# A change to a kernel

A Trainium2 kernel in raw Bass. Each change is traced through the code before it is run; then its result is given, and at the end why.

## The inputs

From the reference program:

~~~python
kernel_name = 'mk_hybrid_d1_jaxref_r8_59cd37'
~~~

The reference program's inputs, by name, type and shape:

~~~text
L0_attn_a_resid: float32 [16, 256, 128]
L0_attn_a_norm_w: float32 [128]
L0_attn_a_skip_w: float32 [256, 128]
L0_attn_a_in_w: float32 [256, 128]
L0_attn_a_conv_w: float32 [256, 1, 4]
L0_attn_a_conv_b: float32 [256]
L0_attn_a_wd1: float32 [64, 256]
L0_attn_a_wd2: float32 [256, 64]
L0_attn_a_wd2_b: float32 [256]
L0_attn_a_wb: float32 [16, 256]
L0_attn_a_wc: float32 [16, 256]
L0_attn_a_A_log: float32 [256, 16]
L0_attn_a_W_D: float32 [256]
L0_attn_a_out_w: float32 [128, 256]
L0_attn_b_W: float32 [400, 128]
L0_ffn_wqkv: float32 [2, 128, 1536]
L0_ffn_q_scale: float32 [2, 64]
L0_ffn_k_scale: float32 [2, 64]
L0_ffn_wo: float32 [2, 512, 128]
L0_ffn_ln_g: float32 [2, 128]
L0_ffn_ln_b: float32 [2, 128]
L0_ffn_w1: float32 [2, 128, 682]
L0_ffn_b1: float32 [2, 682]
L0_ffn_w2: float32 [2, 341, 128]
L0_ffn_b2: float32 [2, 128]
~~~

## The kernel

This version passes the check below. Parts that the changes do not touch are left out, as marked.

~~~python
from contextlib import ExitStack
import concourse.bass as bass
from concourse import mybir
P = 128
F32 = mybir.dt.float32
BF16 = mybir.dt.bfloat16
ALU = mybir.AluOpType
ACT = mybir.ActivationFunctionType
AX = mybir.AxisListType
NSEQ, L, D = 16, 256, 128
T = L // P
E, NS, DD, CONV = 256, 16, 64, 4
EC = E // P
GN = 2
NG = NS // GN
H, DH, W = 8, 64, 64
INNER = H * DH
HID = int(D * 4 * 2 / 3)
HC = (HID + P - 1) // P
HR = [min(P, HID - c * P) for c in range(HC)]
PH, PS = 16, 8
PG = PH // 4
LN_EPS = 1e-5
AHEAD = 2
LN_PARTS = 2
LN_PART = NSEQ // LN_PARTS
CALLS = 2
class Stream:
    def __init__(self, sem, steps):
        self.sem, self.steps = sem, steps
        self.index = {s: n for n, s in enumerate(steps)}
        assert len(self.index) == len(steps)
        self.at = 0
        self.credit = AHEAD * len(steps)
    def __call__(self, i, step):
        return (i + (AHEAD - 1)) * len(self.steps) + (self.index[step] + 1)
    def all(self, i):
        return (i + AHEAD) * len(self.steps)
    def done(self, step):
        assert self.steps[self.at % len(self.steps)] == step, (self.steps[self.at % len(self.steps)], step)
        self.at += 1
        return self.sem, 1
class Stages:
    def __init__(self, new_sem, name, order, stages):
        self.order = order.split()
        self.stage = {s: n for n, st in enumerate(stages) for s in st.split()}
        self.streams = [Stream(new_sem(f"{name}_{n}"), mine) if mine else None for n, mine in
                        enumerate([[s for s in self.order if self.stage[s] == n] for n in range(len(stages))])]
    def at(self, i, step):
        stream = self.streams[self.stage[step]]
        return stream.sem, stream(i, step)
    def done(self, step):
        return self.streams[self.stage[step]].done(step)
def run_windows(eng, stages, step, count):
    n = 1 + max(stages.stage.values())
    def window(k, parity, live):
        for s in stages.order:
            lag = stages.stage[s]
            if lag in live:
                step(s, k - lag, (parity - lag) % 2)
    odd = (count - n + 1) % 2
    for k in range(1, n + odd):
        window(k, k % 2, range(min(k, n)))
    with eng.Fori(0, (count - n + 1) // 2) as p:
        for b in range(2):
            window(2 * p + (n + odd + b), (n + odd + b) % 2, range(n))
    for k in range(count + 1, count + n):
        window(k, k % 2, range(k - count, n))
F_STAGES = [
# ... lines 70 to 74 left out
F_ORDER = {
# ... lines 76 to 80 left out
    "pool": "rn0 vv rv qb0 rn1 qb1 zb"}
P_STAGES = [
    "zc xT xTe g abs min exp ln lg cum hg hi r1 mid mid2 lo hgT he v vc q0 qc0 q1 qc1 k0 kc0 k1 kc1",
    "bc00 e00 s00 ab00 u00 m00 rm00 p00 pT00 pe00 o00 bc01 e01 s01 ab01 u01 m01 rm01 p01 pT01 pe01 o01 "
    "bc02 e02 s02 ab02 u02 m02 rm02 p02 pT02 pe02 o02 bc03 e03 s03 ab03 u03 m03 rm03 p03 pT03 pe03 o03 "
    "bc10 e10 s10 ab10 u10 m10 rm10 p10 pT10 pe10 o10 bc11 e11 s11 ab11 u11 m11 rm11 p11 pT11 pe11 o11 "
    "bc12 e12 s12 ab12 u12 m12 rm12 p12 pT12 pe12 o12 bc13 e13 s13 ab13 u13 m13 rm13 p13 pT13 pe13 o13 rn "
    "y x"]
P_ORDER = {
    "dve": "zc u00 m00 rm00 u01 m01 u02 m02 rm01 pe00 min u03 rm02 pe01 m03 lg cum rm03 hg hi u10 pe02 m10 he "
        "rm10 u11 vc r1 pe03 m11 rm11 u12 m12 pe10 u13 rm12 pe11 m13 mid mid2 rm13 pe12 kc0 pe13 lo kc1 rn y",
    "pe": "bc00 s00 xT bc01 s01 bc02 g s02 bc03 s03 bc10 pT00 s10 o00 pT01 s11 o01 pT02 hgT bc11 s12 pT03 v "
        "bc12 s13 o02 o03 pT10 bc13 q0 pT11 o10 q1 pT12 o11 k0 pT13 o12 k1 o13",
    "act": "e00 ab00 e01 xTe ab01 e02 p00 ab02 abs e03 ab03 p01 exp ln ab10 p02 e10 ab11 p03 e11 ab12 e12 p10 "
        "ab13 p11 e13 qc0 p12 qc1 p13",
    "pool": "x"}
M_STAGES = [
    "sq me rr xr xT xTe xe pad skip gate cv0 cv1 cv2 cv3 xs u bc ue hi r1 mid mid2 lo z abs exp ln pos "
    "delta xx dx",
    "bc0 a0 c0 bx0 h0 hc0 y0 bc1 a1 c1 bx1 h1 hc1 y1 bc2 a2 c2 bx2 h2 hc2 y2 bc3 a3 c3 bx3 h3 hc3 y3 bc4 "
    "a4 c4 bx4 h4 hc4 y4 bc5 a5 c5 bx5 h5 hc5 y5 bc6 a6 c6 bx6 h6 hc6 y6 bc7 a7 c7 bx7 h7 hc7 y7 ys yg "
    "out x"]
M_ORDER = {
# ... lines 104 to 108 left out
def run_layers(eng, stages, step, count):
    n = 1 + max(stages.stage.values())
    assert n == 3 and count % 2 == 0
    def window(k, parity, live, layer_of):
        for s in stages.order:
            lag = stages.stage[s]
            if lag in live:
                layer = layer_of(lag)
                step(s, layer, k - lag - layer * count, (parity - lag) % 2)
    for k in (1, 2):
        window(k, k % 2, range(k), lambda lag: 0)
    for layer in range(2):
        with eng.Fori(0, (count - 2) // 2) as p:
            for b in (1, 0):
                window(2 * p + (layer * count + 4 - b), b, range(n), lambda lag: layer)
        if layer == 0:
            for k in (count + 1, count + 2):
                window(k, k % 2, range(n), lambda lag: int(k - lag > count))
    for k in (2 * count + 1, 2 * count + 2):
        window(k, k % 2, range(k - 2 * count, n), lambda lag: 1)
def build(nc, ins, out):
    with ExitStack() as ctx:
        def sb(name, shape, dt=F32):
            return ctx.enter_context(nc.sbuf_tensor(name, shape, dt))
        m_ctx = ExitStack()
        def m_sb(name, shape, dt=F32):
            return m_ctx.enter_context(nc.sbuf_tensor(name, shape, dt))
        def sem(name):
            return ctx.enter_context(nc.semaphore(name))
        bank = [ctx.enter_context(nc.psum_tensor(f"bank{n}", [P, 512], F32)) for n in range(2)]
        pair = [ctx.enter_context(nc.psum_tensor(f"pair{n}", [P, 1024], F32)) for n in range(3)]
        X = sb("X", [P, NSEQ, L])
        Z = sb("Z", [P, NSEQ, L])
        ident = sb("ident", [P, P])
# ... lines 143 to 159 left out
        const_set = sem("const_set")
# ... lines 161 to 189 left out
        f_last_loaded = sem("f_last_loaded")
        f_table = sem("f_table")
        zeroed = sem("zeroed")
        x_done = sem("x_done")
        pw = dict(wqk=sb("p_wqk", [P, 2, PG, P]), wv=sb("p_wv", [P, D]), wg=sb("p_wg", [P, PH]))
        consts += [(t[:], "p_" + n) for n, t in pw.items()]
        p_v = sb("p_v", [P, 2, T, PH, PS + 1])
        p_g3 = sb("p_g3", [96, 2, L], BF16)
        m_sq = m_sb("m_sq", [P, T, P])
        m_ss = m_sb("m_ss", [P, T])
        m_rr = m_sb("m_rr", [P, T])
        m_xr = m_sb("m_xr", [P, T, P])
        m_xT = m_sb("m_xT", [P, L])
# ... lines 203 to 250 left out
        p_qT = sb("p_qT", [P, 2, PH, L])
        p_kT = sb("p_kT", [P, 2, PG, L])
# ... lines 253 to 257 left out
        p_a = sb("p_a", [P, 2, 4, L])
        p_s = sb("p_s", [P, 2, 4, L])
        p_m = sb("p_m", [P, 2, 4])
        p_rm = sb("p_rm", [P, 2, 4])
        p_p = sb("p_p", [P, 2, 4, L])
        p_pT = sb("p_pT", [P, 2, 8, P])
        p_rn = sb("p_rn", [P, T, PH])
        p_y = sb("p_y", [P, T, PH, PS])
        pe_p, act_p, dve_p, pool_p = (Stages(sem, "p_" + e, P_ORDER[e], P_STAGES) for e in ("pe", "act", "dve", "pool"))
        def credit(eng, *streams):
            for s in streams:
                for t in s.streams if isinstance(s, Stages) else [s]:
                    if t:
                        eng.sem_inc(t.sem, t.credit)
        def half(t, k):
            return t[:, 512 * k:512 * k + 512]
# ... lines 274 to 279 left out
        def m_bcast(g, k):
            return half(pair[1 + g % 2], k).rearrange("p (n l) -> p n l", n=GN)
        def seq(t, i):
            return t[:, i - 1, :]
        def tiles(ap):
            return ap.rearrange("p (t d) -> p t d", t=T)
        def m_before(stages, i, step, g, back):
            return stages.at(i if g >= back else i - 1, f"{step}{(g - back) % NG}")
        M_LAST = NG - 1
        def m_pe(pe, s, i, b):
            k, g = s.rstrip("0123456789"), int("0" + s[len(s.rstrip("0123456789")):])
            if s == "xT":
                pe.wait_ge(*dve_m.at(i, "xr"))
                pe.wait_ge(*dve_m.at(i - 1, "lo"))
                for t in range(T):
                    mm = nc.tensor.transpose(m_xT_ps[:, t * P:t * P + P], m_xr[:, t, :], ident[:])
            elif s == "xe" or s == "skip":
                pe.wait_ge(*act_m.at(i, "xTe"))
                pe.wait_ge(*(dve_m.at(i - 1, "pos") if s == "xe" else act_m.at(i - 1, "gate")))
                o, w = (m_xe_ps, mw["in_w"]) if s == "xe" else (m_sk_ps, mw["skip_w"])
                for c in range(EC):
# ... lines 301 to 311 left out
            elif k == "bc":
                pe.wait_ge(*dve_m.at(i, "lo"))
                pe.wait_ge(*m_before(dve_m, i, "bx", g, 2))
                pe.wait_ge(*m_before(act_m, i, "c", g, 2))
# ... lines 316 to 333 left out
        def m_act(act, s, i, b, z_at):
            k, g = s.rstrip("0123456789"), int("0" + s[len(s.rstrip("0123456789")):])
            if s == "sq":
                act.wait_ge(*pool_m.at(i - 1, "rr"))
                for t in range(T):
                    op = nc.scalar.activation(m_sq[:, t, :], tiles(seq(Z, z_at))[:, t, :], ACT.Square,
                                              accum_out=m_ss[:, t:t + 1])
            elif s == "xTe":
                act.wait_ge(*pe_m.at(i, "xT"))
                op = nc.scalar.activation(m_xT[:], m_xT_ps, ACT.Copy, scale=mw["norm_w"][:])
            elif s == "pad":
                act.wait_ge(*pe_m.at(i, "xe"))
                act.wait_ge(*dve_m.at(i - 1, "cv3"))
                op = nc.scalar.activation(m_pad[:, :, CONV - 1:], m_xe_ps, ACT.Copy)
            elif s == "gate":
                act.wait_ge(*pe_m.at(i, "skip"))
                act.wait_ge(*dve_m.at(i - 2, "yg"))
                op = nc.scalar.activation(m_gate[:, b], m_sk_ps, ACT.Silu)
            elif s == "xs":
                act.wait_ge(*dve_m.at(i, "cv3"))
                act.wait_ge(*dve_m.at(i - 2, "ys"))
                op = nc.scalar.activation(m_xs[:, b], m_xc[:, 1], ACT.Silu)
            elif s == "abs":
                act.wait_ge(*pe_m.at(i, "z"))
                for c in range(EC):
                    op = nc.scalar.activation(m_t[:, 0, c, :], m_xe_ps[:, c, :], ACT.Abs, bias=mw["wd2_b"][:, c:c + 1])
            elif s == "exp":
                act.wait_ge(*act_m.at(i, "abs"))
                op = nc.scalar.activation(m_t[:, 1], m_t[:, 0], ACT.Exp, scale=-1.0)
            elif s == "ln":
                act.wait_ge(*act_m.at(i, "exp"))
                act.wait_ge(*dve_m.at(i - 1, "delta"))
                op = nc.scalar.activation(m_t[:, 2], m_t[:, 1], ACT.Ln, bias=ones[:, 0:1])
            elif k == "a":
                act.wait_ge(const_set, 13)
                act.wait_ge(*dve_m.at(i, "delta"))
                act.wait_ge(*m_before(dve_m, i, "h", g, 2))
                for n in range(GN):
                    for c in range(EC):
                        op = nc.scalar.activation(m_a[:, g % 2, n, c, 1:L], m_delta[:, b, c, 1:L], ACT.Exp,
                                                  scale=m_A[:, c, g * GN + n:g * GN + n + 1])
            elif k == "c":
                act.wait_ge(*pe_m.at(i, f"bc{g}"))
                act.wait_ge(*m_before(pool_m, i, "hc", g, 2))
                op = nc.scalar.activation(m_c[:, g % 2], m_bcast(g, 1), ACT.Copy)
            op.then_inc(*act_m.done(s))
        def m_dve(dve, s, i, b, z_at):
            k, g = s.rstrip("0123456789"), int("0" + s[len(s.rstrip("0123456789")):])
            if s == "xr":
                dve.wait_ge(*pool_m.at(i, "rr"))
                dve.wait_ge(*pe_m.at(i - 1, "xT"))
                for t in range(T):
                    op = nc.vector.tensor_scalar(m_xr[:, t, :], tiles(seq(Z, z_at))[:, t, :], m_rr[:, t:t + 1],
# ... lines 387 to 408 left out
            elif s == "r1":
                dve.wait_ge(*dve_m.at(i, "hi"))
                op = nc.vector.tensor_tensor(m_r[:, 0], m_bc_ps, m_bc[0:32, b], ALU.subtract)
            elif s == "mid":
                dve.wait_ge(*dve_m.at(i, "r1"))
                op = nc.vector.tensor_copy(m_mid[:], m_r[:, 0])
            elif s == "mid2":
                dve.wait_ge(*dve_m.at(i, "r1"))
                op = nc.vector.tensor_copy(m_bc[32:64, b], m_r[:, 0])
            elif s == "lo":
                dve.wait_ge(*dve_m.at(i, "mid"))
                op = nc.vector.tensor_tensor(m_bc[64:96, b], m_r[:, 0], m_mid[:], ALU.subtract)
            elif s == "pos":
                dve.wait_ge(*act_m.at(i, "abs"))
                for c in range(EC):
                    op = nc.vector.tensor_scalar(m_pos[:, c, :], m_xe_ps[:, c, :], mw["wd2_b"][:, c:c + 1], 0.0,
                                                 ALU.add, ALU.max)
            elif s == "delta":
                dve.wait_ge(*dve_m.at(i, "pos"))
                dve.wait_ge(*act_m.at(i, "ln"))
                dve.wait_ge(*act_m.at(i - 2, f"a{M_LAST}"))
                op = nc.vector.tensor_tensor(m_delta[:, b], m_pos[:], m_t[:, 2], ALU.add)
# ... lines 431 to 457 left out
        def m_pool(pool, s, i, b, z_at):
            k, g = s.rstrip("0123456789"), int("0" + s[len(s.rstrip("0123456789")):])
            if s == "me":
                pool.wait_ge(*act_m.at(i, "sq"))
                pool.wait_ge(*dve_m.at(i - 1, "xr"))
                op = nc.gpsimd.tensor_tensor(m_rr[:], m_ss[:], eps_sum[:], ALU.add)
            elif s == "rr":
                pool.wait_ge(*pool_m.at(i, "me"))
                op = nc.gpsimd.tensor_tensor(m_rr[:], m_rr[:], mhalf[:, 0:T], ALU.pow)
            elif s == "xx":
                pool.wait_ge(*dve_m.at(i - 2, "x"))
                op = nc.gpsimd.tensor_tensor(m_xx[:, b], seq(X, z_at), seq(Z, z_at), ALU.add)
            elif s == "dx":
                pool.wait_ge(*dve_m.at(i, "delta"))
                pool.wait_ge(*dve_m.at(i - 2, f"bx{M_LAST}"))
                op = nc.gpsimd.tensor_tensor(m_dx[:, b], m_delta[:, b], m_xs[:, b], ALU.mult)
            elif k == "hc":
                pool.wait_ge(*dve_m.at(i, f"h{g}"))
                pool.wait_ge(*act_m.at(i, f"c{g}"))
                pool.wait_ge(*m_before(pe_m, i, "y", g, 2))
                for n in range(GN):
                    op = nc.gpsimd.tensor_tensor(m_hc[:, g % 2, n], m_h[:, g % 2, n],
                                                 m_c[:, g % 2, n].unsqueeze(1).broadcast_to([P, EC, L]), ALU.mult)
            op.then_inc(*pool_m.done(s))
        def ln_dve(dve, k, ready):
            dve.wait_ge(*ready)
            for i in range(NSEQ):
                for t in range(T):
                    op = nc.vector.bn_stats(lst[:, i, t, :], tiles(X[:, i, :])[:, t, :])
                op.then_inc(ln_stats, 1)
            for half_ in range(LN_PARTS):
                dve.wait_ge(ln_stats, k * NSEQ + (half_ + 1) * LN_PART)
                for i in range(half_ * LN_PART, (half_ + 1) * LN_PART):
                    for t in range(T):
                        op = nc.vector.bn_aggr(lmv[:, i, t, :], lst[:, i, t, :])
                op.then_inc(ln_moments, 1)
            for half_ in range(LN_PARTS):
                q = slice(half_ * LN_PART, (half_ + 1) * LN_PART)
                x, z = (v[:, q, :].rearrange("p i (t d) -> p (i t) d", t=T) for v in (X, Z))
                wide = [P, LN_PART * T, D]
                dve.wait_ge(ln_moments, k * LN_PARTS + half_ + 1)
                nc.vector.tensor_tensor(z, x, lmv[:, q, :, 0].rearrange("p i t -> p (i t)").unsqueeze(2)
                                        .broadcast_to(wide), ALU.subtract).then_inc(ln_centred, 1)
                dve.wait_ge(ln_centred, k * LN_PARTS + half_ + 1)
                dve.wait_ge(ln_rstd, k * LN_PARTS + half_ + 1)
                nc.vector.tensor_tensor(z, z, lrs[:, q, :].rearrange("p i t -> p (i t)").unsqueeze(2)
                                        .broadcast_to(wide), ALU.mult).then_inc(ln_z, LN_PART)
        def ln_pool(pool, k):
            for half_ in range(LN_PARTS):
                q = slice(half_ * LN_PART, (half_ + 1) * LN_PART)
                pool.wait_ge(ln_moments, k * LN_PARTS + half_ + 1)
                nc.gpsimd.tensor_tensor(lve[:, q, :], lmv[:, q, :, 1], eps[:].rearrange("p (i t) -> p i t", t=T),
                                        ALU.add).then_inc(ln_var, 1)
                pool.wait_ge(ln_var, k * LN_PARTS + half_ + 1)
                nc.gpsimd.tensor_tensor(lrs[:, q, :].rearrange("p i t -> p (i t)"),
                                        lve[:, q, :].rearrange("p i t -> p (i t)"),
                                        mhalf[:, 0:LN_PART * T], ALU.pow).then_inc(ln_rstd, 1)
        QK = pair[0][:].rearrange("p (x h d) -> p (x h) d", x=2, h=H)
        SC = pair[1][:].rearrange("p (j k) -> p j k", j=4)
        PT_PS = half(pair[2], 0)
        O_PS = half(pair[2], 1)
        KEYS = [(0, P), (P - W, L)]
        def slot(h):
            return (h % 2) * 2 + (h // 2) % 2
        def part_before(t, g):
            return (f"{t}{g - 1}" if g else f"{t - 1}1", 0) if (t, g) != (0, 0) else ("11", 1)
# ... lines 524 to 627 left out
        def f_act(act, s, i, b):
            k, a = s.rstrip("0123456789"), [int(x) for x in s[len(s.rstrip("0123456789")):]]
            if k == "sq":
                t, = a
                act.wait_ge(*pe_f.at(i, f"qk{t}"))
                act.wait_ge(*(dve_f.at(i, "ss0") if t else dve_f.at(i - 1, "ss1")))
                op = nc.scalar.activation(f_sq[:], pair[0][:], ACT.Square)
            elif k == "ve":
                t, = a
                act.wait_ge(*pe_f.at(i, f"v{t}"))
                act.wait_ge(*pe_f.at(i - 2, "o11"))
                op = nc.scalar.activation(f_v[:, b, t, :, 0:DH], bank[0][:].rearrange("p (h d) -> p h d", h=H), ACT.Copy)
            elif k == "Te":
                t, x = a
                act.wait_ge(*pe_f.at(i, f"T{t}{x}"))
                act.wait_ge(*pe_f.at(i - 2, "s11"))
                T_PS = bank[0][:].rearrange("p (c k) -> p c k", c=4)
                if x:
                    op = nc.scalar.activation(f_kT[:, b, :, t * P:t * P + P], T_PS, ACT.Copy)
                else:
                    for e in range(2):
                        r = slice(DH * e, DH * e + DH)
                        op = nc.scalar.activation(
                            f_qT[r, b].rearrange("p (c e) l -> p c e l", e=2)[:, :, e, t * P:t * P + P], T_PS[r], ACT.Copy)
            elif k == "p":
                t, g = a
                k0, k1 = KEYS[t]
                act.wait_ge(*dve_f.at(i, f"nm{t}{g}"))
                act.wait_ge(*(pe_f.at(i, f"pT{t}0{t}") if g else pe_f.at(i - 1, f"pT{t}1{t}")))
                for j in range(4):
                    op = nc.scalar.activation(f_p[:, t, j, k0:k1], SC[:, j, k0:k1], ACT.Exp, bias=f_nm[:, g, j:j + 1])
            elif k == "pe":
                t, g, y = a
                act.wait_ge(*pe_f.at(i, "pT" + s[2:]))
                act.wait_ge(*(pe_f.at(i, f"o0{g}") if t else pe_f.at(i - 1, f"o1{g}")))
                op = nc.scalar.activation(f_pT[:, g, 4 * y:4 * y + 4, :], PT_PS.rearrange("p (c k) -> p c k", c=4), ACT.Copy)
            elif k == "oe":
                t, = a
                act.wait_ge(*pe_f.at(i, f"oT{t}"))
                act.wait_ge(*pe_f.at(i - 1, "wo"))
                op = nc.scalar.activation(f_oT[:, :, t * P:t * P + P], bank[1][:].rearrange("p (c k) -> p c k", c=4), ACT.Copy)
            elif s == "hb":
                act.wait_ge(*pe_f.at(i, "sh"))
                nc.scalar.activation(f_hb[:, :, 64:128], bank[1][:, 0:128].rearrange("p (t d) -> p t d", t=T), ACT.Copy)
                op = nc.scalar.activation(f_hb[:, :, 0:64], tiles(f_z1[:])[:, :, 0:64], ACT.Copy)
            elif s == "he":
                act.wait_ge(*pe_f.at(i, "hnT"))
                op = nc.scalar.activation(f_hnT[:], bank[1][:, 0:L], ACT.Identity, bias=fw["lb"][:], scale=fw["lg"][:])
            elif s == "g0" or s == "g1":
                act.wait_ge(*pe_f.at(i, "w1a" if s == "g0" else "w1b"))
                for n, c in ((0, 0), (1, 1)) if s == "g0" else ((0, 2),):
                    op = nc.scalar.activation(f_g[0:HR[c], c, :], bank[1][0:HR[c], n * L:n * L + L], ACT.Gelu,
                                              bias=fw["b1"][0:HR[c], 1, c:c + 1])
            op.then_inc(*act_f.done(s))
# ... lines 682 to 694 left out
        def f_dve(dve, s, i, b, z_at, n):
# ... lines 696 to 776 left out
            elif s == "u0" or s == "u1":
                dve.wait_ge(*(act_f.at(i, "g1") if s == "u1" else pe_f.at(i, "w1c")))
                for n, c in ((0, 0), (1, 1)) if s == "u0" else ((1, 2),):
                    r = HR[c]
# ... lines 781 to 788 left out
        def f_pool(pool, s, i, b):
            k, a = s.rstrip("0123456789"), [int(x) for x in s[len(s.rstrip("0123456789")):]]
            if k == "rn":
                t, = a
                pool.wait_ge(*dve_f.at(i, f"cl{t}"))
                pool.wait_ge(*(dve_f.at(i, "kn0") if t else dve_f.at(i - 1, "kn1")))
                op = nc.gpsimd.tensor_tensor(f_rn[:], f_cs[:], mhalf[:], ALU.pow)
            elif k == "qb":
# ... lines 797 to 812 left out
                pool.wait_ge(*dve_f.at(i, "z1"))
                pool.wait_ge(*dve_f.at(i - 1, "z2"))
                op = nc.gpsimd.tensor_tensor(tiles(f_zb[:]), tiles(f_z1[:]),
                                             fw["b2"][:].unsqueeze(1).broadcast_to([P, T, D]), ALU.add)
            op.then_inc(*pool_f.done(s))
        def p_head(g, j):
            return 4 * (2 * (g // 2) + j % 2) + 2 * (g % 2) + j // 2
        def p_before(stages, i, step, t, g, back):
            n = PG * t + g - back
            return stages.at(i if n >= 0 else i - 1, f"{step}{n % (T * PG) // PG}{n % PG}")
        P_LAST = f"{T - 1}{PG - 1}"
        def p_pe(pe, s, i, b):
            k, a = s.rstrip("0123456789"), [int(x) for x in s[len(s.rstrip("0123456789")):]]
            if s == "xT":
                pe.wait_ge(*dve_p.at(i, "zc"))
                pe.wait_ge(*dve_p.at(i - 1, "kc1"))
                for t in range(T):
                    mm = nc.tensor.transpose(bank[0][:, t * P:t * P + P], p_zc[:, t * P:t * P + P], ident[:])
            elif s == "g":
                pe.wait_ge(*act_p.at(i, "xTe"))
                mm = nc.tensor.matmul(bank[0][0:PH, 0:L], pw["wg"][:], p_xT[:], start=True, stop=True)
            elif s == "hgT":
                pe.wait_ge(*dve_p.at(i, "hg"))
                for t in range(T):
                    mm = nc.tensor.matmul(bank[0][:, t * PH:t * PH + PH], p_hg[:, t * P:t * P + P], ident[0:PH, 0:PH],
                                          start=True, stop=True)
            elif s == "v":
                pe.wait_ge(*dve_p.at(i, "he"))
                for t in range(T):
                    mm = nc.tensor.matmul(bank[0][:, t * P:t * P + P], p_xT[:, t * P:t * P + P], pw["wv"][:],
                                          start=True, stop=True)
            elif k == "q" or k == "k":
                y, = a
                pe.wait_ge(*{"q0": dve_p.at(i, "vc"), "q1": act_p.at(i, "qc0"), "k0": act_p.at(i, "qc1"),
                             "k1": dve_p.at(i, "kc0")}[s])
                for g in range(2):
                    mm = nc.tensor.matmul(bank[0][:, g * L:g * L + L], pw["wqk"][:, "qk".index(k), 2 * y + g, :], p_xT[:],
                                          start=True, stop=True)
            elif k == "bc":
                t, g = a
                n = P * (t + 1)
                pe.wait_ge(*dve_p.at(i, "lo"))
                pe.wait_ge(*p_before(act_p, i, "e", t, g, 1))
                for j in range(4):
# ... lines 857 to 860 left out
            elif k == "s":
                t, g = a
                n = P * (t + 1)
                pe.wait_ge(*dve_p.at(i, "kc1"))
                pe.wait_ge(*p_before(act_p, i, "ab", t, g, 1))
                for j in (0, 2, 1, 3):
                    h = p_head(g, j)
                    mm = nc.tensor.matmul(pair[1][:, j * L:j * L + n], p_qT[:, b, h, t * P:t * P + P],
                                          p_kT[:, b, h // 4, 0:n], start=True, stop=True)
            elif k == "pT":
                t, g = a
                pe.wait_ge(*act_p.at(i, f"p{t}{g}"))
                pe.wait_ge(*p_before(dve_p, i, "pe", t, g, 1))
                for j in range(4):
                    for y in range(t + 1):
                        mm = nc.tensor.transpose(pair[2][:, (4 * y + j) * P:(4 * y + j) * P + P],
                                                 p_p[:, g % 2, j, y * P:y * P + P], ident[:])
            elif k == "o":
                t, g = a
                pe.wait_ge(*dve_p.at(i, f"pe{t}{g}"))
                if (t, g) == (0, 0):
                    pe.wait_ge(*dve_p.at(i - 1, "y"))
                for j in range(4):
                    h = p_head(g, j)
                    for y in range(t + 1):
                        mm = nc.tensor.matmul(bank[1][:, (t * PH + h) * (PS + 1):(t * PH + h + 1) * (PS + 1)],
                                              p_pT[:, g % 2, 4 * y + j, :], p_v[:, b, y, h, :], start=y == 0, stop=y == t)
            mm.then_inc(*pe_p.done(s))
        def p_act(act, s, i, b):
            k, a = s.rstrip("0123456789"), [int(x) for x in s[len(s.rstrip("0123456789")):]]
            if s == "xTe":
                act.wait_ge(*pe_p.at(i, "xT"))
                act.wait_ge(*pe_p.at(i - 1, "v"))
                act.wait_ge(*pe_p.at(i - 1, "k1"))
                op = nc.scalar.activation(p_xT[:], bank[0][:, 0:L], ACT.Copy)
            elif s == "abs":
                act.wait_ge(*pe_p.at(i, "g"))
                op = nc.scalar.activation(p_t[:, 0], bank[0][0:PH, 0:L], ACT.Abs)
            elif s == "exp":
                act.wait_ge(*act_p.at(i, "abs"))
                op = nc.scalar.activation(p_t[:, 1], p_t[:, 0], ACT.Exp, scale=-1.0)
            elif s == "ln":
                act.wait_ge(*act_p.at(i, "exp"))
                act.wait_ge(*dve_p.at(i - 1, "lg"))
                op = nc.scalar.activation(p_t[:, 2], p_t[:, 1], ACT.Ln, bias=ones[0:PH, 0:1])
            elif k == "qc":
                y, = a
                act.wait_ge(*pe_p.at(i, f"q{y}"))
                act.wait_ge(*pe_p.at(i - 2, "s" + P_LAST))
                for x in range(4):
                    r = slice(32 * x, 32 * x + 32)
                    op = nc.scalar.activation(p_qT[r, b].rearrange("p (g x) l -> p g x l", x=4)[:, 2 * y:2 * y + 2, x, :],
                                              bank[0][r, :].rearrange("p (g l) -> p g l", g=2), ACT.Copy)
            elif k == "e":
                t, g = a
                n = P * (t + 1)
                act.wait_ge(*pe_p.at(i, f"bc{t}{g}"))
                act.wait_ge(*dve_p.at(i, "he"))
                act.wait_ge(*p_before(dve_p, i, "u", t, g, 2))
                for j in range(4):
                    h = p_head(g, j)
                    op = nc.scalar.activation(p_e[:, g % 2, j, 0:n], pair[0][:, j * L:j * L + n], ACT.Exp, scale=-1.0,
                                              bias=p_hgT[:, b, t, h:h + 1])
            elif k == "ab":
                t, g = a
                n = P * (t + 1)
                act.wait_ge(*pe_p.at(i, f"s{t}{g}"))
                act.wait_ge(*p_before(dve_p, i, "u", t, g, 2))
                op = nc.scalar.activation(p_a[:, g % 2, :, 0:n], pair[1][:].rearrange("p (j l) -> p j l", j=4)[:, :, 0:n],
                                          ACT.Abs)
            elif k == "p":
                t, g = a
                n = P * (t + 1)
                act.wait_ge(*dve_p.at(i, f"rm{t}{g}"))
                act.wait_ge(*p_before(pe_p, i, "pT", t, g, 2))
                for j in range(4):
                    op = nc.scalar.activation(p_p[:, g % 2, j, 0:n], p_s[:, g % 2, j, 0:n], ACT.Square,
                                              scale=p_rm[:, g % 2, j:j + 1])
            op.then_inc(*act_p.done(s))
        def p_dve(dve, s, i, b, z_at):
            k, a = s.rstrip("0123456789"), [int(x) for x in s[len(s.rstrip("0123456789")):]]
            if s == "zc":
                dve.wait_ge(ln_z, 3 * NSEQ)
                dve.wait_ge(*pe_p.at(i - 1, "xT"))
                op = nc.vector.tensor_scalar(p_zc[:], seq(Z, z_at), 1.0, None, ALU.mult)
            elif s == "min":
                dve.wait_ge(*act_p.at(i, "abs"))
                dve.wait_ge(*dve_p.at(i - 1, "hg"))
                op = nc.vector.tensor_scalar(p_t[:, 3], bank[0][0:PH, 0:L], 0.0, None, ALU.min)
            elif s == "lg":
                dve.wait_ge(*act_p.at(i, "ln"))
                dve.wait_ge(*dve_p.at(i, "min"))
                op = nc.vector.tensor_tensor(p_t[:, 4], p_t[:, 3], p_t[:, 2], ALU.subtract)
            elif s == "cum":
                dve.wait_ge(*dve_p.at(i, "lg"))
                op = nc.vector.tensor_tensor_scan(p_t[:, 3], ones[0:PH, :], p_t[:, 4], 0.0, ALU.mult, ALU.add)
            elif s == "hg":
                dve.wait_ge(*dve_p.at(i, "cum"))
                dve.wait_ge(*pe_p.at(i - 1, "hgT"))
                op = nc.vector.tensor_scalar(p_hg[:], p_t[:, 3], 0.5, None, ALU.mult)
            elif s == "hi":
                dve.wait_ge(*dve_p.at(i, "hg"))
                dve.wait_ge(*pe_p.at(i - 2, "bc" + P_LAST))
                op = nc.vector.tensor_copy(p_g3[0:PH, b], p_hg[:])
            elif s == "r1":
                dve.wait_ge(*dve_p.at(i, "hi"))
                op = nc.vector.tensor_tensor(p_t[:, 4], p_hg[:], p_g3[0:PH, b], ALU.subtract)
            elif s == "mid":
                dve.wait_ge(*dve_p.at(i, "r1"))
                op = nc.vector.tensor_copy(p_mid[:], p_t[:, 4])
            elif s == "mid2":
                dve.wait_ge(*dve_p.at(i, "r1"))
                op = nc.vector.tensor_copy(p_g3[32:32 + PH, b], p_t[:, 4])
            elif s == "lo":
                dve.wait_ge(*dve_p.at(i, "mid"))
                op = nc.vector.tensor_tensor(p_g3[64:64 + PH, b], p_t[:, 4], p_mid[:], ALU.subtract)
            elif s == "he":
                dve.wait_ge(*pe_p.at(i, "hgT"))
                dve.wait_ge(*act_p.at(i - 2, "e" + P_LAST))
                op = nc.vector.tensor_copy(p_hgT[:, b], bank[0][:, 0:T * PH].rearrange("p (t h) -> p t h", t=T))
            elif s == "vc":
                dve.wait_ge(*pe_p.at(i, "v"))
                dve.wait_ge(*pe_p.at(i - 2, "o" + P_LAST))
                for t in range(T):
                    op = nc.vector.tensor_copy(p_v[:, b, t, :, 0:PS],
                                               bank[0][:, t * P:t * P + P].rearrange("p (h d) -> p h d", h=PH))
            elif k == "kc":
                y, = a
                dve.wait_ge(*pe_p.at(i, f"k{y}"))
                dve.wait_ge(*pe_p.at(i - 2, "s" + P_LAST))
                op = nc.vector.tensor_copy(p_kT[:, b, 2 * y:2 * y + 2], bank[0][:].rearrange("p (g l) -> p g l", g=2))
            elif k == "u":
# ... lines 993 to 1008 left out
            elif k == "pe":
                t, g = a
                n = 4 * (t + 1)
                dve.wait_ge(*pe_p.at(i, f"pT{t}{g}"))
                dve.wait_ge(*p_before(pe_p, i, "o", t, g, 2))
                op = nc.vector.tensor_copy(p_pT[:, g % 2, 0:n, :], pair[2][:, 0:n * P].rearrange("p (c k) -> p c k", c=n))
            elif s == "rn":
                dve.wait_ge(*pe_p.at(i, "o" + P_LAST))
                op = nc.vector.reciprocal(p_rn[:], bank[1][:, 0:T * PH * (PS + 1)]
                                          .rearrange("p (t h d) -> p t h d", t=T, h=PH)[:, :, :, PS])
            elif s == "y":
                dve.wait_ge(*dve_p.at(i, "rn"))
                dve.wait_ge(*pool_p.at(i - 1, "x"))
                op = nc.vector.tensor_tensor(p_y[:], bank[1][:, 0:T * PH * (PS + 1)]
                                             .rearrange("p (t h d) -> p t h d", t=T, h=PH)[:, :, :, 0:PS],
                                             p_rn[:].unsqueeze(3).broadcast_to([P, T, PH, PS]), ALU.mult)
            op.then_inc(*dve_p.done(s))
        def p_pool(pool, s, i, b, x_at):
            pool.wait_ge(*dve_p.at(i, "y"))
            nc.gpsimd.tensor_tensor(seq(X, x_at), seq(X, x_at), p_y[:].rearrange("p t h d -> p (t h d)"),
                                    ALU.add).then_inc(*pool_p.done(s))
        block = ctx.enter_context(nc.Block())
        @block.sync
        def _(sp):
            xv = ins["x"].rearrange("b (t p) d -> p b t d", p=P)
            for b in range(NSEQ):
                sp.dma_start(tiles(X[:, b, :]), xv[:, b]).then_inc(x_loaded, 16)
            for t, name in consts:
                sp.dma_start(t, ins[name]).then_inc(loaded, 16)
            for call in range(CALLS):
                for layer in range(2):
                    before = (call * 2 + layer) * NSEQ
                    sp.wait_ge(*pe_f.at(before, "v1"))
                    sp.wait_ge(*pe_f.at(before, "qk1"))
                    sp.wait_ge(f_table, call * 2 + layer)
                    for name in f_first:
                        sp.dma_start(fw[name][:], ins["f_" + name][layer]).then_inc(f_first_loaded, 16)
                    sp.wait_ge(*dve_f.at(before, "z2"))
                    for name in f_last:
                        sp.dma_start(fw[name][:], ins["f_" + name][layer]).then_inc(f_last_loaded, 16)
            ov = out.rearrange("b (t p) d -> p b t d", p=P)
            for b in range(NSEQ):
                if b % LN_PART == 0:
                    sp.wait_ge(x_done, NSEQ * (CALLS - 1) + b + LN_PART)
                sp.dma_start(ov[:, b], tiles(X[:, b, :])).then_inc(stored, 16)
            sp.wait_ge(stored, 16 * NSEQ)
        NC = len(consts)
        @block.tensor
        def _(pe):
            credit(pe, pe_m, pe_f, pe_p)
            pe.wait_ge(loaded, 16 * NC)
            run_windows(pe, pe_m, lambda s, i, b: m_pe(pe, s, i, b), NSEQ)
            for call in range(CALLS):
                if call:
                    run_windows(pe, pe_p, lambda s, i, b: p_pe(pe, s, i, b), NSEQ)
                run_layers(pe, pe_f, lambda s, layer, at, b: f_pe(pe, s, (2 * call + layer) * NSEQ + at, b,
                                                                  2 * call + layer + 1), NSEQ)
        @block.scalar
        def _(act):
            credit(act, act_m, act_f, act_p)
            act.wait_ge(loaded, 16 * NC)
            act.wait_ge(const_set, 11)
            nc.scalar.activation(m_A[:], mw["A_log"][:], ACT.Exp).then_inc(const_set, 1)
            act.wait_ge(ln_z, NSEQ)
            run_windows(act, act_m, lambda s, i, b: m_act(act, s, i, b, i), NSEQ)
            for call in range(CALLS):
                if call:
                    act.wait_ge(zeroed, 4)
                    run_windows(act, act_p, lambda s, i, b: p_act(act, s, i, b), NSEQ)
                act.wait_ge(zeroed, 6 if call else 2)
                run_layers(act, act_f, lambda s, layer, at, b: f_act(act, s, (2 * call + layer) * NSEQ + at, b), NSEQ)
        @block.vector
        def _(dve):
            credit(dve, dve_m, dve_f, dve_p)
            ln_dve(dve, 0, (x_loaded, 16 * NSEQ))
            dve.wait_ge(loaded, 16 * NC)
            dve.wait_ge(const_set, 12)
            nc.vector.tensor_scalar(m_A[:], m_A[:], -1.0, None, ALU.mult).then_inc(const_set, 1)
            run_windows(dve, dve_m, lambda s, i, b: m_dve(dve, s, i, b, i), NSEQ)
            ln_dve(dve, 1, dve_m.at(NSEQ, "x"))
            for call in range(CALLS):
                if call:
                    run_windows(dve, dve_p, lambda s, i, b: p_dve(dve, s, i, b, i), NSEQ)
                    ln_dve(dve, 3, pool_p.at(NSEQ, "x"))
                dve.wait_ge(ln_z, (2 + 2 * call) * NSEQ)
                run_layers(dve, dve_f, lambda s, layer, at, b: f_dve(dve, s, (2 * call + layer) * NSEQ + at, b, at,
                                                                     2 * call + layer + 1), NSEQ)
                dve.wait_ge(*dve_f.at((call + 1) * 2 * NSEQ, "z2"))
                for half_ in range(LN_PARTS):
                    q = slice(half_ * LN_PART, (half_ + 1) * LN_PART)
                    nc.vector.tensor_tensor(X[:, q, :], X[:, q, :], Z[:, q, :], ALU.add).then_inc(x_done, LN_PART)
                if call == 0:
                    ln_dve(dve, 2, (x_done, NSEQ))
        @block.gpsimd
        def _(pool):
            credit(pool, pool_m, pool_f, pool_p)
            nc.gpsimd.memset(ones[:], 1.0).then_inc(const_set, 1)
            nc.gpsimd.memset(mhalf[:], -0.5).then_inc(const_set, 1)
            nc.gpsimd.memset(m_pad[:, :, 0:CONV - 1], 0.0).then_inc(const_set, 1)
            nc.gpsimd.memset(m_a[:, :, :, :, 0:1], 0.0).then_inc(const_set, 1)
            nc.gpsimd.memset(f_hT[:, 0:1], 0.0).then_inc(const_set, 1)
            nc.gpsimd.memset(f_v[:, :, :, :, DH:DH + 1].rearrange("p b t h d -> p (b t) h d"), 1.0).then_inc(const_set, 1)
            nc.gpsimd.memset(f_p[:], 0.0).then_inc(const_set, 1)
            nc.gpsimd.memset(p_v[:, :, :, :, PS:PS + 1].rearrange("p b t h d -> p (b t) h d"), 1.0).then_inc(const_set, 1)
            nc.gpsimd.memset(p_g3[:], 0.0).then_inc(const_set, 1)
            nc.gpsimd.memset(eps[:], LN_EPS).then_inc(const_set, 1)
            nc.gpsimd.memset(eps_sum[:], LN_EPS * D).then_inc(const_set, 1)
            pool.wait_ge(const_set, 11)
            ln_pool(pool, 0)
            run_windows(pool, pool_m, lambda s, i, b: m_pool(pool, s, i, b, i), NSEQ)
            ln_pool(pool, 1)
            for call in range(CALLS):
                if call:
                    run_windows(pool, pool_p, lambda s, i, b: p_pool(pool, s, i, b, i), NSEQ)
                    ln_pool(pool, 3)
                pool.wait_ge(*(pool_p.at(NSEQ, "x") if call else dve_m.at(NSEQ, "x")))
                for b in range(2):
                    nc.gpsimd.memset(f_qT[:, b], 0.0).then_inc(zeroed, 1)
                run_layers(pool, pool_f, lambda s, layer, at, b: f_pool(pool, s, (2 * call + layer) * NSEQ + at, b), NSEQ)
                if call == 0:
                    pool.wait_ge(*dve_f.at(2 * NSEQ, "z2"))
                    for b in range(2):
                        nc.gpsimd.memset(p_qT[:, b], 0.0).then_inc(zeroed, 1)
                    ln_pool(pool, 2)
def shape_constants(np, bf16):
# ... lines 1134 to 1160 left out
def lay_out(np, a):
    def chunks(w):
        return w.reshape(-1, P, w.shape[-1]).transpose(1, 0, 2)
    def col(v):
        return v.reshape(-1, P).T
# ... lines 1166 to 1177 left out
    out["m_A_log"] = chunks(a[m + "A_log"])
    out["m_W_D"] = col(a[m + "W_D"])
    w = a["L0_attn_b_W"]
    qk = np.zeros((P, 2, PG, P), w.dtype)
    for x in range(2):
        for h in range(PH):
            qk[:, x, h // 4, 32 * (h % 4):32 * (h % 4) + PS] = w[x * D + h * PS:x * D + (h + 1) * PS].T
    out["p_wqk"] = qk
    out["p_wv"] = w[2 * D:3 * D].T
    out["p_wg"] = w[3 * D:].T
    out["f_wqkv"] = a[f + "wqkv"]
    out["f_wo"] = np.stack([chunks(x) for x in a[f + "wo"]])
    out["f_w1"] = a[f + "w1"]
# ... lines 1191 to 1201 left out
def kernel(**inputs):
# ... lines 1203 to 1210 left out
    for name, v in arrays.items():
        v = np.ascontiguousarray(v)
        feeds[f"in_{name}"] = v
        ins[name] = nc.dram_tensor(f"in_{name}", v.shape, mb.dt.from_np(v.dtype), kind="ExternalInput").ap()
    out = nc.dram_tensor("out_x", (NSEQ, L, D), F32, kind="ExternalOutput").ap()
# ... lines 1216 to 1219 left out
~~~

## The check

Each version is built for the chip and then run in the instruction-level simulator with its race detector on. The run must end, and the outputs must be finite and agree with the reference within bounds. A version can fail by a data race, a semaphore race, a deadlock, NaN or inf, wrong values, a read of memory that it has not written, or a refusal by the build. The simulator fills memory that was never written with NaN and refuses most reads of bytes that still belong to an earlier tile.

## Change 1, to the kernel above

~~~diff
--- before.py
+++ after.py
@@ -84,14 +84,16 @@
     "bc00 e00 s00 ab00 u00 m00 rm00 p00 pT00 pe00 o00 bc01 e01 s01 ab01 u01 m01 rm01 p01 pT01 pe01 o01 "
     "bc02 e02 s02 ab02 u02 m02 rm02 p02 pT02 pe02 o02 bc03 e03 s03 ab03 u03 m03 rm03 p03 pT03 pe03 o03 "
     "bc10 e10 s10 ab10 u10 m10 rm10 p10 pT10 pe10 o10 bc11 e11 s11 ab11 u11 m11 rm11 p11 pT11 pe11 o11 "
-    "bc12 e12 s12 ab12 u12 m12 rm12 p12 pT12 pe12 o12 bc13 e13 s13 ab13 u13 m13 rm13 p13 pT13 pe13 o13 rn "
-    "y x"]
+    "bc12 e12 s12 ab12 u12 m12 rm12 p12 pT12 pe12 o12 bc13 e13 s13 ab13 u13 m13 rm13 p13 pT13 pe13 o13 "
+    "ot0",
+    "ot1 OT0 rn0 y0 OT1 rn1 y1 x"]
 P_ORDER = {
-    "dve": "zc u00 m00 rm00 u01 m01 u02 m02 rm01 pe00 min u03 rm02 pe01 m03 lg cum rm03 hg hi u10 pe02 m10 he "
-        "rm10 u11 vc r1 pe03 m11 rm11 u12 m12 pe10 u13 rm12 pe11 m13 mid mid2 rm13 pe12 kc0 pe13 lo kc1 rn y",
-    "pe": "bc00 s00 xT bc01 s01 bc02 g s02 bc03 s03 bc10 pT00 s10 o00 pT01 s11 o01 pT02 hgT bc11 s12 pT03 v "
+    "dve": "ot1 zc u00 m00 rn0 rm00 y0 u01 m01 rn1 u02 y1 m02 rm01 pe00 min u03 rm02 pe01 m03 lg cum rm03 hg hi "
+        "u10 pe02 m10 he rm10 u11 vc r1 pe03 m11 rm11 u12 m12 ot0 pe10 u13 rm12 pe11 m13 mid mid2 rm13 pe12 kc0 pe13 "
+        "lo kc1",
+    "pe": "bc00 s00 OT0 bc01 s01 OT1 bc02 s02 xT bc03 g s03 bc10 pT00 s10 o00 pT01 s11 o01 pT02 hgT bc11 s12 pT03 v "
         "bc12 s13 o02 o03 pT10 bc13 q0 pT11 o10 q1 pT12 o11 k0 pT13 o12 k1 o13",
-    "act": "e00 ab00 e01 xTe ab01 e02 p00 ab02 abs e03 ab03 p01 exp ln ab10 p02 e10 ab11 p03 e11 ab12 e12 p10 "
+    "act": "e00 ab00 e01 ab01 e02 xTe p00 ab02 abs e03 ab03 p01 exp ln ab10 p02 e10 ab11 p03 e11 ab12 e12 p10 "
         "ab13 p11 e13 qc0 p12 qc1 p13",
     "pool": "x"}
 M_STAGES = [
@@ -193,7 +195,7 @@
         x_done = sem("x_done")
         pw = dict(wqk=sb("p_wqk", [P, 2, PG, P]), wv=sb("p_wv", [P, D]), wg=sb("p_wg", [P, PH]))
         consts += [(t[:], "p_" + n) for n, t in pw.items()]
-        p_v = sb("p_v", [P, 2, T, PH, PS + 1])
+        p_v = sb("p_v", [P, 2, T, PH, 32])
         p_g3 = sb("p_g3", [96, 2, L], BF16)
         m_sq = m_sb("m_sq", [P, T, P])
         m_ss = m_sb("m_ss", [P, T])
@@ -261,6 +263,7 @@
         p_rm = sb("p_rm", [P, 2, 4])
         p_p = sb("p_p", [P, 2, 4, L])
         p_pT = sb("p_pT", [P, 2, 8, P])
+        p_oT = sb("p_oT", [P, T, PG, P])
         p_rn = sb("p_rn", [P, T, PH])
         p_y = sb("p_y", [P, T, PH, PS])
         pe_p, act_p, dve_p, pool_p = (Stages(sem, "p_" + e, P_ORDER[e], P_STAGES) for e in ("pe", "act", "dve", "pool"))
@@ -365,7 +368,7 @@
                 act.wait_ge(*dve_m.at(i - 1, "delta"))
                 op = nc.scalar.activation(m_t[:, 2], m_t[:, 1], ACT.Ln, bias=ones[:, 0:1])
             elif k == "a":
-                act.wait_ge(const_set, 13)
+                act.wait_ge(const_set, 14)
                 act.wait_ge(*dve_m.at(i, "delta"))
                 act.wait_ge(*m_before(dve_m, i, "h", g, 2))
                 for n in range(GN):
@@ -816,7 +819,11 @@
                                              fw["b2"][:].unsqueeze(1).broadcast_to([P, T, D]), ALU.add)
             op.then_inc(*pool_f.done(s))
         def p_head(g, j):
-            return 4 * (2 * (g // 2) + j % 2) + 2 * (g % 2) + j // 2
+            return 4 * g + j
+        def p_place(g, j):
+            return 2 * (g // 2) + j % 2, 2 * (g % 2) + j // 2
+        OT_PS = bank[1][:].rearrange("p (g q) -> p g q", g=PG)
+        O_HEADS = bank[0][:].rearrange("p (h d) -> p h d", h=PH)
         def p_before(stages, i, step, t, g, back):
             n = PG * t + g - back
             return stages.at(i if n >= 0 else i - 1, f"{step}{n % (T * PG) // PG}{n % PG}")
@@ -826,6 +833,7 @@
             if s == "xT":
                 pe.wait_ge(*dve_p.at(i, "zc"))
                 pe.wait_ge(*dve_p.at(i - 1, "kc1"))
+                pe.wait_ge(*dve_p.at(i - 2, "y1"))
                 for t in range(T):
                     mm = nc.tensor.transpose(bank[0][:, t * P:t * P + P], p_zc[:, t * P:t * P + P], ident[:])
             elif s == "g":
@@ -864,9 +872,9 @@
                 pe.wait_ge(*dve_p.at(i, "kc1"))
                 pe.wait_ge(*p_before(act_p, i, "ab", t, g, 1))
                 for j in (0, 2, 1, 3):
-                    h = p_head(g, j)
-                    mm = nc.tensor.matmul(pair[1][:, j * L:j * L + n], p_qT[:, b, h, t * P:t * P + P],
-                                          p_kT[:, b, h // 4, 0:n], start=True, stop=True)
+                    c, x = p_place(g, j)
+                    mm = nc.tensor.matmul(pair[1][:, j * L:j * L + n], p_qT[:, b, 4 * c + x, t * P:t * P + P],
+                                          p_kT[:, b, c, 0:n], start=True, stop=True)
             elif k == "pT":
                 t, g = a
                 pe.wait_ge(*act_p.at(i, f"p{t}{g}"))
@@ -878,13 +886,18 @@
             elif k == "o":
                 t, g = a
                 pe.wait_ge(*dve_p.at(i, f"pe{t}{g}"))
-                if (t, g) == (0, 0):
-                    pe.wait_ge(*dve_p.at(i - 1, "y"))
-                for j in range(4):
-                    h = p_head(g, j)
-                    for y in range(t + 1):
-                        mm = nc.tensor.matmul(bank[1][:, (t * PH + h) * (PS + 1):(t * PH + h + 1) * (PS + 1)],
-                                              p_pT[:, g % 2, 4 * y + j, :], p_v[:, b, y, h, :], start=y == 0, stop=y == t)
+                if g == 0:
+                    pe.wait_ge(*(dve_p.at(i, "ot0") if t else dve_p.at(i - 1, "ot1")))
+                for y in range(t + 1):
+                    for j in range(4):
+                        mm = nc.tensor.matmul(OT_PS[32 * j:32 * j + 32, g, :], p_v[:, b, y, p_head(g, j), :],
+                                              p_pT[:, g % 2, 4 * y + j, :], start=y == 0, stop=y == t)
+            elif k == "OT":
+                t, = a
+                pe.wait_ge(*dve_p.at(i, "ot1"))
+                pe.wait_ge(*(dve_p.at(i, "y0") if t else dve_p.at(i, "ot0")))
+                for g in range(PG):
+                    mm = nc.tensor.transpose(bank[0][:, g * P:g * P + P], p_oT[:, t, g, :], ident[:])
             mm.then_inc(*pe_p.done(s))
         def p_act(act, s, i, b):
             k, a = s.rstrip("0123456789"), [int(x) for x in s[len(s.rstrip("0123456789")):]]
@@ -1012,19 +1025,24 @@
                 dve.wait_ge(*pe_p.at(i, f"pT{t}{g}"))
                 dve.wait_ge(*p_before(pe_p, i, "o", t, g, 2))
                 op = nc.vector.tensor_copy(p_pT[:, g % 2, 0:n, :], pair[2][:, 0:n * P].rearrange("p (c k) -> p c k", c=n))
-            elif s == "rn":
-                dve.wait_ge(*pe_p.at(i, "o" + P_LAST))
-                op = nc.vector.reciprocal(p_rn[:], bank[1][:, 0:T * PH * (PS + 1)]
-                                          .rearrange("p (t h d) -> p t h d", t=T, h=PH)[:, :, :, PS])
-            elif s == "y":
-                dve.wait_ge(*dve_p.at(i, "rn"))
+            elif k == "ot":
+                t, = a
+                dve.wait_ge(*pe_p.at(i, f"o{t}{PG - 1}"))
+                dve.wait_ge(*pe_p.at(i - 1, f"OT{t}"))
+                op = nc.vector.tensor_copy(p_oT[:, t], OT_PS)
+            elif k == "rn":
+                t, = a
+                dve.wait_ge(*pe_p.at(i, f"OT{t}"))
+                op = nc.vector.reciprocal(p_rn[:, t], O_HEADS[:, :, PS])
+            elif k == "y":
+                t, = a
+                dve.wait_ge(*dve_p.at(i, f"rn{t}"))
                 dve.wait_ge(*pool_p.at(i - 1, "x"))
-                op = nc.vector.tensor_tensor(p_y[:], bank[1][:, 0:T * PH * (PS + 1)]
-                                             .rearrange("p (t h d) -> p t h d", t=T, h=PH)[:, :, :, 0:PS],
-                                             p_rn[:].unsqueeze(3).broadcast_to([P, T, PH, PS]), ALU.mult)
+                op = nc.vector.tensor_tensor(p_y[:, t], O_HEADS[:, :, 0:PS],
+                                             p_rn[:, t].unsqueeze(2).broadcast_to([P, PH, PS]), ALU.mult)
             op.then_inc(*dve_p.done(s))
         def p_pool(pool, s, i, b, x_at):
-            pool.wait_ge(*dve_p.at(i, "y"))
+            pool.wait_ge(*dve_p.at(i, "y1"))
             nc.gpsimd.tensor_tensor(seq(X, x_at), seq(X, x_at), p_y[:].rearrange("p t h d -> p (t h d)"),
                                     ALU.add).then_inc(*pool_p.done(s))
         block = ctx.enter_context(nc.Block())
@@ -1067,13 +1085,14 @@
         def _(act):
             credit(act, act_m, act_f, act_p)
             act.wait_ge(loaded, 16 * NC)
-            act.wait_ge(const_set, 11)
+            act.wait_ge(const_set, 12)
             nc.scalar.activation(m_A[:], mw["A_log"][:], ACT.Exp).then_inc(const_set, 1)
             act.wait_ge(ln_z, NSEQ)
             run_windows(act, act_m, lambda s, i, b: m_act(act, s, i, b, i), NSEQ)
             for call in range(CALLS):
                 if call:
                     act.wait_ge(zeroed, 4)
+                    nc.scalar.preload_act_table_set("natural_log_exp_and_others")
                     run_windows(act, act_p, lambda s, i, b: p_act(act, s, i, b), NSEQ)
                 act.wait_ge(zeroed, 6 if call else 2)
                 run_layers(act, act_f, lambda s, layer, at, b: f_act(act, s, (2 * call + layer) * NSEQ + at, b), NSEQ)
@@ -1082,7 +1101,7 @@
             credit(dve, dve_m, dve_f, dve_p)
             ln_dve(dve, 0, (x_loaded, 16 * NSEQ))
             dve.wait_ge(loaded, 16 * NC)
-            dve.wait_ge(const_set, 12)
+            dve.wait_ge(const_set, 13)
             nc.vector.tensor_scalar(m_A[:], m_A[:], -1.0, None, ALU.mult).then_inc(const_set, 1)
             run_windows(dve, dve_m, lambda s, i, b: m_dve(dve, s, i, b, i), NSEQ)
             ln_dve(dve, 1, dve_m.at(NSEQ, "x"))
@@ -1109,11 +1128,12 @@
             nc.gpsimd.memset(f_hT[:, 0:1], 0.0).then_inc(const_set, 1)
             nc.gpsimd.memset(f_v[:, :, :, :, DH:DH + 1].rearrange("p b t h d -> p (b t) h d"), 1.0).then_inc(const_set, 1)
             nc.gpsimd.memset(f_p[:], 0.0).then_inc(const_set, 1)
-            nc.gpsimd.memset(p_v[:, :, :, :, PS:PS + 1].rearrange("p b t h d -> p (b t) h d"), 1.0).then_inc(const_set, 1)
+            nc.gpsimd.memset(p_v[:, :, :, :, 0:PS + 1].rearrange("p b t h d -> p (b t) h d"), 1.0).then_inc(const_set, 1)
+            nc.gpsimd.memset(p_v[:, :, :, :, PS + 1:].rearrange("p b t h d -> p (b t) h d"), 0.0).then_inc(const_set, 1)
             nc.gpsimd.memset(p_g3[:], 0.0).then_inc(const_set, 1)
             nc.gpsimd.memset(eps[:], LN_EPS).then_inc(const_set, 1)
             nc.gpsimd.memset(eps_sum[:], LN_EPS * D).then_inc(const_set, 1)
-            pool.wait_ge(const_set, 11)
+            pool.wait_ge(const_set, 12)
             ln_pool(pool, 0)
             run_windows(pool, pool_m, lambda s, i, b: m_pool(pool, s, i, b, i), NSEQ)
             ln_pool(pool, 1)
@@ -1181,7 +1201,8 @@
     qk = np.zeros((P, 2, PG, P), w.dtype)
     for x in range(2):
         for h in range(PH):
-            qk[:, x, h // 4, 32 * (h % 4):32 * (h % 4) + PS] = w[x * D + h * PS:x * D + (h + 1) * PS].T
+            c, r = 2 * (h // 8) + h % 2, 2 * (h // 4 % 2) + h // 2 % 2
+            qk[:, x, c, 32 * r:32 * r + PS] = w[x * D + h * PS:x * D + (h + 1) * PS].T
     out["p_wqk"] = qk
     out["p_wv"] = w[2 * D:3 * D].T
     out["p_wg"] = w[3 * D:].T
~~~

### Trace

1. Hunks in order.
 - `P_STAGES`/`P_ORDER`: third stage `ot1 OT0 rn0 y0 OT1 rn1 y1 x`, with `ot0` ending stage 1. The DVE, PE and ACT orders are rearranged, and `xTe` moves behind `e02`.
 - `p_v`: last dim 9 to 32. New `p_oT` [P,2,4,128]. `const_set` thresholds rise by one.
 - `p_head` becomes `4*g+j`; `p_place`, `OT_PS` (bank[1]) and `O_HEADS` (bank[0]) are new.
 - `xT` gains a wait on `y1` of i-2. `s` indexes by `p_place`.
 - `o` writes transposed heads to bank[1]; `OT` transposes `p_oT` into bank[0].
 - `ot`, `rn`, `y` are rewritten per t; pool waits `y1`.
 - An activation table preload is added; `p_v` gets two memsets.
 - `lay_out` permutes the `p_wqk` slots.

2. Head mapping. Head h = 4g+j has g = h//4 and j = h%4. `p_place` gives c = 2*(h//8) + h%2 and x = 2*((h//4)%2) + (h//2)%2, which are exactly `c` and `r` of `lay_out`. `qc` puts rows 32x of chunk c into `p_qT` slot 4c+x, the slot `s` reads. For h = 6: g = 1, j = 2, c = 0, x = 3 on both sides. Gate bias and V use natural h through `p_head`. The `bc` lines are partly left out.

3. `const_set`. Pool makes 12 increments (ones, mhalf, m_pad, m_a, f_hT, f_v, f_p, two for p_v, p_g3, eps, eps_sum). ACT waits 12 and makes 13; DVE waits 13 and makes 14; step `a` waits 14. The counts agree. The memsets cover columns 0..8 and 9..31 of `p_v`, so all 32 are written before `vc` replaces 0..7 and leaves the 1.0 at column 8.

4. `o` in PSUM. Is interleaving four accumulation groups in one bank safe? The loop is y outside, j inside, and each j writes partitions 32j..32j+31, one quadrant. The Trainium skill's PSUM page says the first matmul's clear covers bank × quadrants written, so j = 1's `start` does not touch j = 0's bits. For t = 1, y = 1 adds onto its own y = 0 product with no other start in that quadrant between. Output starts 0/32/64/96 are column tile starts. Columns g*128..+128 fill the bank at g = 3. `OT` then puts head 4g+j at columns 32*(4g+j) of bank[0], matching `O_HEADS`; column 8 is the denominator.

5. Bank[1] and `p_oT` reuse. `ot0` waits `o03` and o10 waits `ot0`; `ot1` waits `o13` and the next sequence's o00 waits `ot1` of i-1. `ot0` and `ot1` wait the previous `OT0` and `OT1`. Each pair is ordered.

6. Bank[0] reuse in window k. `OT0` belongs to sequence k-2 and follows `s00` of k-1, which waits `kc1` of k-1, the last stage 0 reader. `OT1` waits `y0`. `xT` of k overwrites bank[0] and waits `dve_p.at(i - 2, "y1")`, so it follows the last head read. The data is protected; whether the wait can be met is the next question.

7. Windows. The stage maximum is 2, so n = 3, count = 16, odd = 0: windows 1 and 2, then 3..16 in the loop, then 17 and 18. DVE stage 2 has five steps (ot1 rn0 y0 rn1 y1) and credit 10. In window 1 `xT` waits `at(-1,"y1")` = 0*5+5 = 5. In window 2 it waits `at(0,"y1")` = 10. Credit meets both. In window 3 it waits `at(1,"y1")` = 2*5+5 = 15, which needs the real `y1` of sequence 1, issued by DVE in window 3 itself.

8. Can DVE reach `y1` in window 3? Its order is `ot1 zc u00 m00 rn0 rm00 y0 u01 m01 rn1 u02 y1 m02`.
 - `ot1`(1) needs `o13`(1), made in window 2. `zc`(3) needs an `xT` of window 2. Both go.
 - `u00` needs `e00`/`ab00` of sequence 2, fed by `bc00` and `s00`, PE's first items. These go.
 - `rn0` needs `OT0`, third on PE. `y0` needs `rn0` and an earlier pool `x`. These go.
 - `u01` needs `ab01`, from `s01`, ahead of `OT1` on PE. `OT1` then has `y0`, and `rn1` goes.
 - Next is `u02`, before `y1`.

9. What does `u02` need? The `u` lines are left out. The printed ones fix its inputs: `ab` writes `p_a[:, g % 2, ...]` and waits `p_before(dve_p, i, "u", t, g, 2)` before rewriting a slot, so `u` is the reader of `p_a`. `s` may overwrite pair[1] once the previous `ab` is done, so `u` does not take its scores from PSUM instead. Hence `u02` consumes what `ab02` wrote and has to follow it.

10. Can `ab02` run? ACT's order is now `e00 ab00 e01 ab01 e02 xTe p00 ab02`. `e02` has `bc02`, behind `OT1`, and `u00`. Then `xTe` of sequence 3 executes `act.wait_ge(*pe_p.at(i, "xT"))`, ahead of `ab02` in the same in-order stream. PE has run `bc02` and `s02` and stands at `xT` of sequence 3, waiting `y1` of sequence 1.

11. The loop closes: `xT`(3) waits `y1`(1); `y1`(1) sits behind `u02`(2) on DVE; `u02`(2) waits `ab02`(2); `ab02`(2) sits behind `xTe`(3) on ACT; `xTe`(3) waits `xT`(3). Could the credit or the previous window break it? The DVE stage 2 semaphore is at 10 after credit, and window 3 adds `ot1` = 11, `rn0` = 12, `y0` = 13, `rn1` = 14. It stops at 14 against the 15 needed, and no other step increments that stream.

12. Was the edge there before? The old `xT` waited only `zc` and `kc1` of i-1, and `xTe` before `ab01` closed no cycle. The added `y1` wait, with `u02` ahead of `y1` and `xTe` ahead of `ab02`, makes it.

13. Remaining places. Pool `x` follows `y1`, and `ln_dve` 3 waits `pool_p.at(NSEQ, "x")`, so the handover to the f layers stays ordered. SBUF grows by 5888 bytes for `p_v` and 4096 for `p_oT`; the total cannot be formed from printed lines. The Trainium skill does not say whether the table preload call is accepted, and only the builder decides that.

14. Weighing. Layout, banks and constants agree. The dependency cycle in window 3 does not depend on timing: PE, ACT and DVE all stop with one semaphore at 14 of 15. The remaining doubts are the unseen `u` wait and the unformed space sum. The forecast is a hang in the third window of the call 1 `p` phase.

Verdict before the run: it deadlocks (chance of passing: 7 in 100).

### Result

The version deadlocked.

~~~text
DeadlockException: Deadlock detected!
simulate(): machine quiescent with 9 timeline(s) still parked — deadlock:
  Core 0: DVE waits for ACT, ACT waits for PE, PE waits for DVE.
  The program has branches, so an instruction said to be still to come may never run.
  Core 0: DVE is stuck at I-11918 (RegisterAlu, just before kernel.py:1011): p_act_1 (Sem138) is 77 and must be >= 79. ACT I-7665 (Activation, kernel.py:935) adds 1 on each pass of its loop, and ACT is stuck in that loop at I-15360; 71 more instructions would add to it.
  Core 0: ACT is stuck at I-15360 (FusedRegOps, just before kernel.py:908): p_pe_0 (Sem134) is 32 and must be >= 33. PE I-3053 (Matmult, kernel.py:838) would add 1, but comes 1 instruction after I-3052, where PE is stuck; 15 more instructions would add to it.
  Core 0: PE is stuck at I-3052 (Matmult, kernel.py:838): p_dve_2 (Sem141) is 14 and must be >= 15. DVE I-11839 (TensorCopy, kernel.py:1032) adds 1 on each pass of its loop, and DVE is stuck in that loop at I-11918; 19 more instructions would add to it.
  Core 0: PL is stuck at I-15585 (FusedRegOps, just before kernel.py:1046): p_dve_2 (Sem141) is 14 and must be >= 15. DVE I-11839 (TensorCopy, kernel.py:1032) adds 1 on each pass of its loop, and DVE is stuck in that loop at I-11918; 19 more instructions would add to it.
  Core 0: SP is stuck at I-132 (EventSemaphore, just before kernel.py:1063): f_pe_0 (Sem118) is 306 and must be >= 445. PE I-4020 (Matmult, kernel.py:53
~~~

## Why change 1 failed

Another version passed the same check. Against the failing version:

~~~diff
--- before.py
+++ after.py
@@ -88,7 +88,7 @@
     "ot0",
     "ot1 OT0 rn0 y0 OT1 rn1 y1 x"]
 P_ORDER = {
-    "dve": "ot1 zc u00 m00 rn0 rm00 y0 u01 m01 rn1 u02 y1 m02 rm01 pe00 min u03 rm02 pe01 m03 lg cum rm03 hg hi "
+    "dve": "ot1 zc u00 m00 rn0 rm00 y0 u01 m01 rn1 y1 u02 m02 rm01 pe00 min u03 rm02 pe01 m03 lg cum rm03 hg hi "
         "u10 pe02 m10 he rm10 u11 vc r1 pe03 m11 rm11 u12 m12 ot0 pe10 u13 rm12 pe11 m13 mid mid2 rm13 pe12 kc0 pe13 "
         "lo kc1",
     "pe": "bc00 s00 OT0 bc01 s01 OT1 bc02 s02 xT bc03 g s03 bc10 pT00 s10 o00 pT01 s11 o01 pT02 hgT bc11 s12 pT03 v "
~~~

Three in-order streams wait in a ring during window 3 of the p phase.

- **PE:** it reaches `xT` of sequence 3 and runs the new `pe.wait_ge(*dve_p.at(i - 2, "y1"))`. The DVE stage 2 stream has five steps and a credit of 10, so the wait asks for 15. `ot1`, `rn0`, `y0` and `rn1` bring it to 14.
- **DVE:** its order is `rn1 u02 y1`, so it stands at `u02`. The message gives `p_act_1` as 77 against 79. ACT stage 1 has 24 steps and a credit of 48. Sequence 1 makes 72, `e02` of sequence 2 is 77, `p00` 78 and `ab02` 79, so `u02` waits for `ab02`.
- **ACT:** `xTe` stands ahead of `p00` and `ab02` and waits for `xT`, with `p_pe_0` at 32 against 33 (credit 16, two sequences of 8).

Pool only trails, waiting for the same `y1`.

The repair puts `y1` before `u02`. `y1` needs only `rn1` and an earlier Pool `x`, so `xT`, `xTe` and `ab02` can follow. This cures the cycle; the `xT` wait remains.

The rule comes from the code and the message: a wait at the head of an in-order stream blocks everything behind it. A chip would hang too (not run): the Trainium skill's page on debugging hangs names unsatisfiable semaphore waits as a cause.

The trace in hindsight. The forecast was right. Step 11 decided it, closing the ring from `xT`(3) through `y1`(1), `u02`(2), `ab02`(2) and `xTe`(3), with the 14 of 15 that the message prints. Step 9 rested on the left-out `u` lines and inferred the wait from `p_a`; the message's 79, which counts out to `ab02`, confirms it. Of the doubts in step 13, the run shows that the build accepts the preload call and that the buffers fit. The layout, bank and accumulation findings of steps 2 to 6 were not fully tested by this run, which stopped early; the passing version keeps those lines.

To carry over. When a buffer-reuse wait is added across engines in a software-pipelined kernel, walk every engine's order string in the first window where credit no longer meets the wait. Check that the awaited step does not sit behind an item that needs work queued after the waiter or its consumers.
